# A change to a kernel

A Trainium2 kernel in raw Bass. Each change is traced through the code before it is run; then its result is given, and at the end why.

## The inputs

From the reference program:

~~~python
kernel_name = 'mk_perceiver_d1_seqx_r4_c2b384'
~~~

The reference program's inputs, by name, type and shape:

~~~text
x: float32 [32, 32, 256]
ctx_1024: float32 [32, 257, 256]
L0_xattn_Wq: float32 [256, 256]
L0_xattn_bq: float32 [256]
L0_xattn_Wk: float32 [256, 256]
L0_xattn_bk: float32 [256]
L0_xattn_Wv: float32 [256, 256]
L0_xattn_bv: float32 [256]
L0_attn_Wq: float32 [256, 1024]
L0_attn_Wk: float32 [256, 1024]
L0_attn_Wv: float32 [256, 1024]
L0_attn_Wo: float32 [1024, 256]
L0_attn_W_feat: float32 [64, 128]
L0_ffn_w1: float32 [1024, 256]
L0_ffn_w2: float32 [256, 1024]
~~~

## The kernel

This version passes the check below. Parts that the changes do not touch are left out, as marked.

~~~python
from contextlib import ExitStack
import concourse.bass as bass
import numpy as np
from concourse import mybir
F32 = mybir.dt.float32
F32R = mybir.dt.float32r
BF16 = mybir.dt.bfloat16
ALU = mybir.AluOpType
ACT = mybir.ActivationFunctionType
AX = mybir.AxisListType
P = 128
B, T, D = 32, 32, 256
L = 257
NG = B * T // P
BG = P // T
PT = 2 * T
DC = D // P
H, HD, NF = 16, 64, 128
E = H * HD
HALF_E = E // 2
PAIRS = H // 2
STEPS = 2 * PAIRS
HALF = NG // 2
TOK = HALF * P
VW = HD + 1
HID = 4 * D
HC = HID // P
LN_EPS, DEN_EPS, Q_EPS = 1e-5, 1e-6, 1e-5
ROUND = 12582912.0
CB = 3
def build(nc, x, ctx, ctxT, xWq, bq, xWk, bk, xWvT, bv, aWq, aWk, aWv, aWo, Wf, w1T, w2T,
          ident_d, mask_d, seq_d, out):
    with ExitStack() as stack:
        def sem(name):
            return stack.enter_context(nc.semaphore(name))
        def bank(name, shape, dt=F32):
            return stack.enter_context(nc.psum_tensor(name, shape, dt))
# ... lines 38 to 40 left out
            def __init__(self, at):
                self.at = at
            def take(self, name, shape, dt=F32):
                t = nc.alloc_sbuf_tensor_at(name, shape, dt, offset=self.at)
                self.at += (int(np.prod(shape[1:])) * size[dt] + 31) // 32 * 32
                return t
        keep = Region(base)
        res = keep.take("res", [P, NG, D])
# ... lines 49 to 51 left out
        w1q = keep.take("w1q", [P, DC, HID], BF16)
# ... lines 53 to 64 left out
        lnm = keep.take("lnm", [P, 3, NG, 2])
        lnv = keep.take("lnv", [P, 3, NG])
        lnr = keep.take("lnr", [P, 3, NG])
# ... lines 68 to 83 left out
        cT = [z.take(f"cT{i}", [P, DC, BG, L]) for i in range(CB)]
        cn = [z.take(f"cn{i}", [P, BG, 2, D]) for i in range(CB)]
# ... lines 86 to 96 left out
        w1_raw = z2.take("w1_raw", [P, DC, HID])
# ... lines 98 to 114 left out
        cl = z.take("cl", [P, NG, D])
        z.at = max(z.at, z2.at - 2 * size[F32] * 2 * HALF * PT)
        xn2 = [z.take(f"xn2_{i}", [P, D]) for i in range(2)]
# ... lines 118 to 134 left out
        top = max(z.at, z2.at, z3.at)
        assert top <= nc.sbuf_usable_end, (top, nc.sbuf_usable_end)
        b0, b1, b2, b3 = (bank(f"b{i}", [P, 512]) for i in range(4))
        b45 = bank("b45", [P, 2, 512])
        b67 = bank("b67", [P, 2, 512])
        b4, b5, b6, b7 = b45[:, 0, :], b45[:, 1, :], b67[:, 0, :], b67[:, 1, :]
        def qk_bank(j, m):
            return (b7, b6)[m][:, 0:D] if j < 2 else b7[:, m * D:(m + 1) * D]
        def proj_bank(s, t):
            return (b5, b7)[t] if s == 0 else (b0, b1)[t][:]
        ld_x = [sem(f"ld_x{i}") for i in range(3)]
        ld_m, ld_bq, ld_bk, ld_ident, ld_bv = (sem(n) for n in ("ld_m", "ld_bq", "ld_bk", "ld_ident", "ld_bv"))
        ld_c, ld_wv, ld_xwv, ld_w1, ld_w2, ld_qk, ld_wo, ld_cl = (
            sem(n) for n in ("ld_consts", "ld_wv", "ld_xwv", "ld_w1", "ld_w2",
                             "ld_qk", "ld_wo", "ld_cl"))
        ld_cT = [sem(f"ld_cT{i}") for i in range(CB)]
        ld_cn = [sem(f"ld_cn{i}") for i in range(CB)]
        stored = [sem(f"stored{i}") for i in range(2)]
        dve_step = sem("dve_step")
        setup_pool, setup_dve = sem("setup_pool"), sem("setup_dve")
        m_mm, m_h, m_l = sem("m_mm"), sem("m_h"), sem("m_l")
# ... lines 156 to 161 left out
        ln_rstd = [sem(f"ln_rstd{i}") for i in range(3)]
        ln_out = [sem(f"ln_out{i}") for i in range(3)]
        t_sum = sem("t_sum")
        xT_mm, xT_h, xT_l = sem("xT_mm"), sem("xT_h"), sem("xT_l")
# ... lines 166 to 169 left out
        wv_mm, x1_cp = sem("wv_mm"), sem("x1_cp")
        nT_mm, nT_h, nT_l = sem("nT_mm"), sem("nT_h"), sem("nT_l")
        v_mm, v_cp = sem("v_mm"), sem("v_cp")
        w_split = sem("w_split")
# ... lines 174 to 186 left out
        def _(sp):
            def load_ctx(g):
                if g >= CB:
                    sp.wait_ge(sc_mm, g - CB + 1)
                sp.dma_start(cT[g % CB][:], ctxT[:, BG * g:BG * (g + 1), :].rearrange(
                    "(c p) b k -> p c b k", p=P)).then_inc(ld_cT[g % CB], 16)
                if g >= CB:
                    sp.wait_ge(av_mm, g - CB + 1)
                sp.dma_start(cn[g % CB][:], ctx[BG * g:BG * (g + 1), 0:2 * P, :].rearrange(
                    "b (p c) d -> p b c d", c=2)).then_inc(ld_cn[g % CB], 16)
            def load_pair(p):
                for t, w in enumerate((aWq, aWk)):
                    sp.dma_start(wp_raw[:, t], w.rearrange("(c p) n -> p c n", p=P)[:, :, p * P:(p + 1) * P]
                                 ).then_inc(ld_qk, 16)
            def load_x(n, g0, g1):
                sp.dma_start(res[:, g0:g1, :], x.rearrange("(g p) d -> p g d", p=P)[:, g0:g1, :]).then_inc(ld_x[n], 16)
            load_x(0, 0, 2)
            sp.dma_start(xwk[:], xWk.rearrange("(c p) d -> p c d", p=P)).then_inc(ld_m, 16)
            load_x(1, 2, 4)
            load_ctx(0)
            load_x(2, 4, NG)
            load_ctx(1)
            sp.dma_start(wv_raw[:], aWv.rearrange("(c p) n -> p c n", p=P)).then_inc(ld_wv, 16)
            load_ctx(2)
            sp.dma_start(mask[:], mask_d).then_inc(ld_c, 16)
            sp.dma_start(feat[0:HD, :], Wf).then_inc(ld_c, 16)
            sp.dma_start(feat[HD:P, :], Wf).then_inc(ld_c, 16)
            for g in range(3, NG):
                if g == NG - 2:
                    load_pair(0)
                load_ctx(g)
            sp.wait_ge(av_cp, NG)
            sp.dma_start(w1_raw[:], w1T.rearrange("(c p) n -> p c n", p=P)).then_inc(ld_w1, 16)
            sp.dma_start(w2_raw[:], w2T.rearrange("(c p) n -> p c n", p=P)).then_inc(ld_w2, 16)
            sp.dma_start(wo[:], aWo.rearrange("(c p) n -> p c n", p=P)).then_inc(ld_wo, 16)
            for p in range(1, PAIRS):
                sp.wait_ge(w_split, p * 4)
                load_pair(p)
            outv = out.rearrange("(g p) d -> g p d", p=P)
            for g in range(NG):
                sp.wait_ge(fin_r, g + 1)
                sp.dma_start(outv[g], fin[g % 2][:]).then_inc(stored[g % 2], 16)
            for s in stored:
                sp.wait_ge(s, 16 * NG // 2)
        @block.gpsimd
        def _(pool):
            nc.gpsimd.memset(ones[:], 1.0).then_inc(setup_pool, 1)
            nc.gpsimd.memset(va[:, :, :, HD:VW], 1.0).then_inc(setup_pool, 1)
            def x_rstd(j):
                pool.wait_ge(ln_var[0], j + 1)
                nc.gpsimd.tensor_tensor(lnr[:, 0, 2 * j:2 * j + 2], lnv[:, 0, 2 * j:2 * j + 2],
                                        mh[:, 0:2], ALU.pow).then_inc(ln_rstd[0], 1)
            def add_bias(g):
                pool.wait_ge(ln_out[0], g + 1)
                if g == 0:
                    pool.wait_ge(ld_bv, 16)
                nc.gpsimd.tensor_tensor(res[:, g, :], res[:, g, :], bvb[:], ALU.add).then_inc(res_b, 1)
            def rstd(n, g):
                pool.wait_ge(ln_var[n], g + 1)
                nc.gpsimd.tensor_tensor(lnr[:, n, g:g + 1], lnv[:, n, g:g + 1], mh[:, 0:1],
                                        ALU.pow).then_inc(ln_rstd[n], 1)
            def x2_norm(g):
                pool.wait_ge(ln_rstd[1], g + 1)
                if g >= 2:
                    pool.wait_ge(nT_mm, g - 1)
                nc.gpsimd.tensor_scalar(xn2[g % 2][:], res[:, g, :], lnm[:, 1, g, 0:1], lnr[:, 1, g:g + 1],
                                        ALU.subtract, ALU.mult).then_inc(ln_out[1], 1)
            pool.wait_ge(setup_dve, 1)
            x_rstd(0)
            x_rstd(1)
            pool.wait_ge(ln_out[0], 4)
            pool.wait_ge(ld_xwv, 16)
            nc.gpsimd.tensor_copy(xwv_hi[:], xwv[:]).then_inc(split1, 1)
            pool.wait_ge(split1, 1)
            for c in range(DC):
                nc.gpsimd.tensor_tensor(xwv_lo[:, c], xwv[:, c], xwv_hi[:, c].bitcast(F32),
                                        ALU.subtract).then_inc(split1, 1)
            for g in range(3):
                add_bias(g)
            x_rstd(2)
            def split_pair(p, waits):
                if waits is not None:
                    pool.wait_ge(a_mm, waits)
                pool.wait_ge(ld_qk, p * 32 + 32)
                ones_c = ones[:].rearrange("p (c n) -> p c n", c=1).broadcast_to([P, DC, P])
                for t in range(2):
                    nc.gpsimd.tensor_tensor(wp_hi[:, t], wp_raw[:, t], ones_c, ALU.mult).then_inc(w_split, 1)
                for t in range(2):
                    pool.wait_ge(w_split, p * 4 + 1 + t)
                    nc.gpsimd.tensor_tensor(wp_lo[:, t], wp_raw[:, t], wp_hi[:, t].bitcast(F32),
                                            ALU.subtract).then_inc(w_split, 1)
            for g in range(NG):
                rstd(1, g)
                x2_norm(g)
                if g == 0:
                    add_bias(3)
                if g == 1:
                    x_rstd(3)
                if 2 <= g < 4:
                    add_bias(2 * g)
                    add_bias(2 * g + 1)
                if g == 4:
                    split_pair(0, None)
            def squares_low(s):
                for t in range(2):
                    pool.wait_ge(sq_f, 2 * s + t + 1)
                    pool.wait_ge(sq_h, 2 * s + t + 1)
                    if s >= 2:
                        pool.wait_ge(f_mm, 4 * (s - 2) + 2 * t + 2)
                    nc.gpsimd.tensor_tensor(sq_lo[s % 2][t][:], sq[s % 2][t][:], sq_hi[s % 2][t][:].bitcast(F32),
                                            ALU.subtract).then_inc(sq_l, 1)
            for s in range(STEPS):
                if s % 2 == 1 and s // 2 + 1 < PAIRS:
                    split_pair(s // 2 + 1, 2 * s + 2)
                squares_low(s)
            def quantise_w(n, raw, dst):
                nc.gpsimd.tensor_scalar(dst, raw, wsum[:, 6 + n:7 + n], None, ALU.is_lt).then_inc(w_low, 1)
                pool.wait_ge(w_low, 2 * n + 1)
                nc.gpsimd.tensor_scalar(raw, raw, wsum[:, 4 + n:5 + n], None, ALU.is_gt).then_inc(w_low, 1)
                pool.wait_ge(w_low, 2 * n + 2)
                nc.gpsimd.tensor_tensor(dst, raw, dst, ALU.subtract).then_inc(w_quant, 1)
            pool.wait_ge(w_half, 2)
            quantise_w(0, w1_raw[:].rearrange("p c n -> p (c n)"), w1q[:].rearrange("p c n -> p (c n)"))
            quantise_w(1, w2_raw[:].rearrange("p c n -> p (c n)"), w2q[:].rearrange("p c n -> p (c n)"))
            def round_a(g):
                pool.wait_ge(a_scale, g + 1)
                if g >= 1:
                    pool.wait_ge(aq_r, g)
                nc.gpsimd.tensor_scalar(xr3[:], xn3[:], qsc[:, 2, g:g + 1], ROUND, ALU.mult, ALU.add).then_inc(ar_r, 1)
            def round_h(g):
                pool.wait_ge(h_scale, g + 1)
                if g >= 1:
                    pool.wait_ge(hq_r, g)
                nc.gpsimd.tensor_scalar(hr[:], hid[g % 2][:], qsc[:, 6, g:g + 1], ROUND, ALU.mult,
                                        ALU.add).then_inc(hr_r, 1)
# ... lines 322 to 328 left out
        def _(act):
            def copy(dst, src):
                return nc.scalar.activation(dst, src, ACT.Copy)
            def xT(j):
                act.wait_ge(xT_mm, j + 1)
                if j >= 2:
                    act.wait_ge(qk_mm, 2 * j - 2)
                copy(xT_hi[:, :, (j % 2) * 2 * P:(j % 2 + 1) * 2 * P], b5.rearrange("p (c n) -> p c n", c=DC)
                     ).then_inc(xT_h, 1)
            def qk(j):
                at = (j % 2) * 2 * P
                for m in range(DC):
                    act.wait_ge(qk_mm, 2 * j + m + 1 if j < 2 else 2 * j + 2)
                    if j == 0 and m == 0:
                        act.wait_ge(u_cp, 1)
                    nc.scalar.activation(qkT[j // 2][:, m, at:at + 2 * P], qk_bank(j, m), ACT.Identity,
                                         bias=bqk[:, 2, m:m + 1]).then_inc(qk_cp, 1)
            def exp(g):
                act.wait_ge(sc_bias, g + 1)
                if g >= 2:
                    act.wait_ge(pT_mm, g - 1)
                    act.wait_ge(av_cp, g - 1)
                nc.scalar.activation(prob[g % 2][:, 0:L], b1[:, 0:L], ACT.Exp, bias=sm[:, 2, g:g + 1],
                                     accum_out=sm[:, 3, g:g + 1]).then_inc(sc_exp, 1)
            def pTc(g):
                act.wait_ge(pT_mm, g + 1)
                if g >= 1:
                    act.wait_ge(av_mm, g)
                copy(pT[:], b3[:, 0:2 * P]).then_inc(pT_cp, 1)
            def avT(g):
                act.wait_ge(avT_mm, g + 1)
                if g >= 1:
                    act.wait_ge(wv_mm, g)
                copy(avT_hi[:], b4[:, D:2 * D]).then_inc(avT_h, 1)
            def nT(g):
                act.wait_ge(nT_mm, g + 1)
                copy(nT_hi[:, :, g * P:(g + 1) * P], b0[:, D:2 * D]).then_inc(nT_h, 1)
            def vcopy(g, hh):
                act.wait_ge(v_mm, 2 * g + hh + 1)
                if g == 0:
                    act.wait_ge(setup_pool, 2)
                copy(va[:, g, hh * 8:hh * 8 + 8, 0:HD], (b2[:], b6)[hh].rearrange("p (h d) -> p h d", d=HD)
                     ).then_inc(v_cp, 1)
            def weight_sum(n, raw, junk_out, load):
                act.wait_ge(load, 16)
                nc.scalar.activation(junk_out, raw, ACT.Abs, accum_out=wsum[:, n:n + 1]).then_inc(w_sum, 1)
            def squares(s):
                for t in range(2):
                    act.wait_ge(a_mm, s * 2 + 1 + t)
                    if s >= 2:
                        act.wait_ge(sq_l, 2 * (s - 2) + t + 1)
                        act.wait_ge(f_mm, 4 * (s - 2) + 2 * t + 2)
                    nc.scalar.activation(sq[s % 2][t][:], proj_bank(s, t), ACT.Square).then_inc(sq_f, 1)
                    nc.scalar.activation(sq_hi[s % 2][t][:], proj_bank(s, t), ACT.Square).then_inc(sq_h, 1)
            def split_wv(hh):
                if hh == 0:
                    act.wait_ge(ld_wv, 16)
                cols = slice(HALF_E * hh, HALF_E * (hh + 1))
                copy(wv_hi[:, :, cols], wv_raw[:, :, cols]).then_inc(wv_h, 1)
            act.dma_start(xwq[:], xWq.rearrange("(c p) d -> p c d", p=P)).then_inc(ld_m, 16)
            act.dma_start(bqk[:, 0, :], bq).then_inc(ld_bq, 16)
            act.dma_start(ident[:], ident_d).then_inc(ld_ident, 16)
            act.dma_start(bqk[:, 1, :], bk).then_inc(ld_bk, 16)
            act.dma_start(xwv[:], xWvT.rearrange("(c p) d -> p c d", p=P)).then_inc(ld_xwv, 16)
            for b in range(BG):
                act.dma_start(cl[T * b:T * (b + 1), :, :], ctx[:, 2 * P, :].rearrange(
                    "(g b) d -> b g d", b=BG)[b:b + 1].broadcast_to([T, NG, D])).then_inc(ld_cl, 16)
            act.dma_start(bvb[:], bv.rearrange("(a d) -> a d", a=1).broadcast_to([P, D])).then_inc(ld_bv, 16)
            act.wait_ge(m_mm, 1)
            copy(m_hi[:], b4.rearrange("p (c d) -> p c d", c=DC)).then_inc(m_h, 1)
            xT(0)
            qk(0)
            xT(1)
            for i in range(NG + 2):
                if 0 <= i - 1 < NG:
                    avT(i - 1)
                if i < NG:
                    exp(i)
                if i == 0:
                    qk(1)
                if 0 <= i - 2 < NG:
                    vcopy(i - 2, 0)
                if i < NG:
                    pTc(i)
                if i == 0 or i == 1:
                    split_wv(i)
                if i == 1 or i == 3:
                    xT((i + 3) // 2)
                if i == 2 or i == 4:
                    qk((i + 2) // 2)
                if i == NG + 1:
                    squares(0)
                if 0 <= i - 2 < NG:
                    vcopy(i - 2, 1)
                if 0 <= i - 1 < NG:
                    nT(i - 1)
            weight_sum(0, w1_raw[:], w1q[:], ld_w1)
            def features(s):
                if s >= 2:
                    act.wait_ge(s_mm, s - 1)
                for t in range(2):
                    for a in range(2):
                        act.wait_ge(f_mm, 4 * s + 2 * t + a + 1)
                        nc.scalar.activation(phi[s % 2][t][a][:], (b2, b3)[a][:], ACT.Exp).then_inc(f_exp, 1)
            for i in range(1, STEPS + 1):
                if i < STEPS:
                    squares(i)
                features(i - 1)
                if i == 1:
                    weight_sum(1, w2_raw[:], w2q[:], ld_w2)
            def yTc(g):
                act.wait_ge(yT_mm, 2 * g + 1)
                if g >= 2:
                    act.wait_ge(o_mm, g - 1)
                copy(yT[g % 2][:, 0:4, :], b0[:]).then_inc(yT_a, 1)
            def cast_a(g):
# ... lines 445 to 486 left out
        def _(dve):
            count = [0]
            def link(ins):
                count[0] += 1
                ins.then_inc(dve_step, 1)
                dve.wait_ge(dve_step, count[0])
            def mark(ins):
                count[0] += 1
                ins.then_inc(dve_step, 1)
            def settle():
                dve.wait_ge(dve_step, count[0])
            def stats(n, g0, g1):
                for g in range(g0, g1):
                    mark(nc.vector.bn_stats(lns[:, n, g, :], res[:, g, :]))
                settle()
                for g in range(g0, g1):
                    mark(nc.vector.bn_aggr(lnm[:, n, g, :], lns[:, n, g, :]))
                settle()
                nc.vector.tensor_scalar(lnv[:, n, g0:g1], lnm[:, n, g0:g1, 1], LN_EPS, None,
                                        ALU.add).then_inc(ln_var[n], 1)
            def normalise(dst, n, g):
                dve.wait_ge(ln_rstd[n], g // 2 + 1 if n == 0 else g + 1)
                return nc.vector.tensor_scalar(dst, res[:, g, :], lnm[:, n, g, 0:1], lnr[:, n, g:g + 1],
                                               ALU.subtract, ALU.mult)
            def x_norm(g):
                if g >= HALF:
                    dve.wait_ge(xT_mm, (g - HALF) // 2 + 1)
                    dve.wait_ge(t_sum, g - HALF + 1)
                normalise(xn[:, g % HALF, :], 0, g).then_inc(ln_out[0], 1)
            def xT(j):
                dve.wait_ge(xT_h, j + 1)
                if j >= 2:
                    dve.wait_ge(qk_mm, 2 * j - 2)
                at = slice((j % 2) * 2 * P, (j % 2 + 1) * 2 * P)
                nc.vector.tensor_tensor(xT_lo[:, :, at], b5.rearrange("p (c n) -> p c n", c=DC),
                                        xT_hi[:, :, at].bitcast(F32), ALU.subtract).then_inc(xT_l, 1)
            def t_dot(g):
                dve.wait_ge(ln_out[0], g + 1)
                dve.wait_ge(xT_mm, g // 2 + 1)
                nc.vector.tensor_tensor_reduce(xn[:, g % HALF, :], xn[:, g % HALF, :], v1b[:, 0:D], 1.0, 0.0, ALU.mult,
                                               ALU.add, sm[:, 6, g:g + 1]).then_inc(t_sum, 1)
            def t_bias(j):
                t_dot(2 * j)
                t_dot(2 * j + 1)
                dve.wait_ge(t_sum, 2 * j + 2)
                link(nc.vector.tensor_scalar(sm[:, 5, 2 * j:2 * j + 2], sm[:, 6, 2 * j:2 * j + 2],
                                             v1b[:, D:D + 1], None, ALU.add))
            nc.vector.memset(mh[:], -0.5).then_inc(setup_dve, 1)
            nc.vector.memset(neg_half[:].bitcast(F32), -0.5).then_inc(setup_dve, 1)
            dve.wait_ge(ld_x[0], 16)
            stats(0, 0, 2)
            x_norm(0)
            x_norm(1)
            dve.wait_ge(ld_x[1], 16)
            stats(0, 2, 4)
            dve.wait_ge(m_h, 1)
            nc.vector.tensor_tensor(m_lo[:], b4.rearrange("p (c d) -> p c d", c=DC), m_hi[:].bitcast(F32),
                                    ALU.subtract).then_inc(m_l, 1)
            xT(0)
            x_norm(2)
# ... lines 547 to 555 left out
            def avT(g):
                dve.wait_ge(avT_h, g + 1)
                if g >= 1:
                    dve.wait_ge(wv_mm, g)
                nc.vector.tensor_tensor(avT_lo[:], b4[:, D:2 * D], avT_hi[:].bitcast(F32),
                                        ALU.subtract).then_inc(avT_l, 1)
            def softmax_bias(g):
                dve.wait_ge(sc_mm, g + 1)
                link(nc.vector.tensor_reduce(sm[:, 0, g:g + 1], b1[:, 0:L], AX.X, ALU.max))
                link(nc.vector.tensor_tensor(sm[:, 1, g:g + 1], sm[:, 0, g:g + 1], sm[:, 5, g:g + 1], ALU.add))
                nc.vector.tensor_tensor(sm[:, 2, g:g + 1], sm[:, 5, g:g + 1], sm[:, 1, g:g + 1],
                                        ALU.subtract).then_inc(sc_bias, 1)
            def avc(g):
                dve.wait_ge(av_mm, g + 1)
                if g >= 1:
                    dve.wait_ge(avT_mm, g)
                if g == 0:
                    dve.wait_ge(ld_cl, 16 * BG)
                nc.vector.scalar_tensor_tensor(out=av[:], in0=cl[:, g, :], scalar=prob[g % 2][:, L - 1:L],
                                               in1=b4[:, 0:D], op0=ALU.mult, op1=ALU.add).then_inc(av_cp, 1)
            def x1(g):
                dve.wait_ge(wv_mm, g + 1)
                dve.wait_ge(res_b, g + 1)
                nc.vector.scalar_tensor_tensor(out=res[:, g, :], in0=b0[:, 0:D], scalar=sm[:, 4, g:g + 1],
                                               in1=res[:, g, :], op0=ALU.mult, op1=ALU.add).then_inc(x1_cp, 1)
            def nT(g):
                dve.wait_ge(nT_h, g + 1)
                nc.vector.tensor_tensor(nT_lo[:, :, g * P:(g + 1) * P], b0[:, D:2 * D].rearrange("p (c n) -> p c n", c=DC),
                                        nT_hi[:, :, g * P:(g + 1) * P].bitcast(F32), ALU.subtract).then_inc(nT_l, 1)
            def inverse_sum(g):
                dve.wait_ge(sc_exp, g + 1)
                mark(nc.vector.reciprocal(sm[:, 4, g:g + 1], sm[:, 3, g:g + 1]))
            def weight_scales():
                dve.wait_ge(w_bc, 1)
                nc.vector.tensor_scalar(wsum[:, 2:4], b5[:, 508:510], 1.0 / (D * HID), Q_EPS, ALU.mult,
                                        ALU.max).then_inc(w_scale, 1)
                dve.wait_ge(w_scale, 1)
                for at, half in ((4, 0.5), (6, -0.5)):
                    nc.vector.tensor_scalar(wsum[:, at:at + 2], wsum[:, 2:4], half, None, ALU.mult).then_inc(w_half, 1)
            def copies(s):
                for t in range(2):
                    dve.wait_ge(sq_h, 2 * s + t + 1)
                    if s >= 2:
                        dve.wait_ge(f_mm, 4 * (s - 2) + 2 * t + 2)
                    nc.vector.tensor_copy(x_hi[s % 2][t][:], proj_bank(s, t)).then_inc(x_h, 1)
                    dve.wait_ge(x_h, 2 * s + t + 1)
                    nc.vector.tensor_tensor(x_lo[s % 2][t][:], proj_bank(s, t), x_hi[s % 2][t][:].bitcast(F32),
                                            ALU.subtract).then_inc(x_l, 1)
            def split_features():
                link(nc.vector.tensor_copy(feat_hi[:], feat[:]))
                mark(nc.vector.tensor_tensor(feat_lo[:], feat[:], feat_hi[:].bitcast(F32), ALU.subtract))
            def split_wv_low(hh, c):
                dve.wait_ge(wv_h, hh + 1)
                cols = slice(HALF_E * hh, HALF_E * (hh + 1))
                nc.vector.tensor_tensor(wv_lo[:, c, cols], wv_raw[:, c, cols], wv_hi[:, c, cols].bitcast(F32),
                                        ALU.subtract).then_inc(wv_l, 1)
            for i in range(NG + 2):
                if i < NG:
                    softmax_bias(i)
                if 0 <= i - 1 < NG:
                    avT(i - 1)
                if i == 0:
                    t_bias(1)
                    dve.wait_ge(ld_x[2], 16)
                    stats(0, 4, 6)
                if i == 1:
                    split_wv_low(0, 0)
                if i == 2:
                    split_wv_low(1, 0)
                    split_wv_low(1, 1)
                if i == 3:
                    x_norm(6)
                    x_norm(7)
                if i == 3 or i == 4:
                    t_bias(i - 1)
                if i < NG:
                    inverse_sum(i)
                if 0 <= i - 1 < NG:
                    settle()
                    x1(i - 1)
                    dve.wait_ge(x1_cp, i)
                    stats(1, i - 1, i)
                if i == 2:
                    stats(0, 6, 8)
                if i == 1 or i == 3:
                    xT((i + 3) // 2)
                if i < NG:
                    avc(i)
                if i == 0:
                    x_norm(4)
                    x_norm(5)
                if i == 1:
                    split_wv_low(0, 1)
                if i == 5:
                    nc.vector.tensor_copy(identb[:], ident[:]).then_inc(id_cp, 1)
                    dve.wait_ge(ld_c, 48)
                    split_features()
                if 0 <= i - 1 < NG:
                    nT(i - 1)
            def masked(s):
                dve.wait_ge(s_mm, s + 1)
                if s >= 2:
                    dve.wait_ge(n_mm, s - 1)
                nc.vector.tensor_tensor(
                    smk[s % 2][:], b45[:, s % 2, :].rearrange("p (g n) -> p g n", n=PT),
                    mask[:].rearrange("p (a n) -> p a n", a=1).broadcast_to([P, 2 * HALF, PT]),
                    ALU.mult).then_inc(s_mask, 1)
            def outputs(s):
                h, pair = s % 2, s // 2
# ... lines 665 to 670 left out
                dve.wait_ge(n_rden, s + 1)
                for a in range(2):
                    nc.vector.tensor_tensor(
                        y[:, HALF * h:HALF * (h + 1), pair * P + a * HD:pair * P + (a + 1) * HD], acc[:, a, :, 0:HD],
                        rden[:, h, HALF * a:HALF * (a + 1)].rearrange("p (g o) -> p g o", o=1).broadcast_to([P, HALF, HD]),
                        ALU.mult).then_inc(n_y, 1)
            copies(0)
            for i in range(1, STEPS):
                copies(i)
                if i == 2:
                    weight_scales()
                if i >= 2:
                    masked(i - 2)
                if i >= 3:
                    outputs(i - 3)
            def yTc(g):
                dve.wait_ge(yT_mm, 2 * g + 2)
                if g >= 2:
                    dve.wait_ge(o_mm, g - 1)
                nc.vector.tensor_copy(yT[g % 2][:, 4:8, :].rearrange("p c n -> p (c n)"), b1[:]).then_inc(yT_d, 1)
# ... lines 691 to 696 left out
            def x2(g):
                dve.wait_ge(o_mm, g + 1)
                nc.vector.tensor_tensor(res[:, g, :], b2[:, 0:D], res[:, g, :], ALU.add).then_inc(x2_cp, 1)
                dve.wait_ge(x2_cp, g + 1)
                stats(2, g, g + 1)
            def scales(k, n, g, ready):
# ... lines 703 to 705 left out
                nc.vector.tensor_scalar(qsc[:, k + 3, g:g + 1], qsc[:, k + 1, g:g + 1], wsum[:, 2 + n:3 + n],
                                        None, ALU.mult).then_inc(out_scale[n], 1)
            def quant_a(g):
                if g >= 1:
                    dve.wait_ge(ar_r, g)
                normalise(xn3[:], 2, g).then_inc(ln_out[2], 1)
                dve.wait_ge(ln_out[2], g + 1)
                link(nc.vector.tensor_reduce(qsc[:, 0, g:g + 1], xn3[:], AX.X, ALU.max, apply_absolute_value=True))
                scales(0, 0, g, a_scale)
# ... lines 715 to 719 left out
            def final(g):
# ... lines 721 to 724 left out
                nc.vector.scalar_tensor_tensor(out=fin[g % 2][:], in0=b7[:, 0:D], scalar=qsc[:, 7, g:g + 1],
                                               in1=res[:, g, :], op0=ALU.mult, op1=ALU.add).then_inc(fin_r, 1)
            for i in range(NG + 4):
                if 0 <= i - 4 < NG:
# ... lines 729 to 738 left out
        def _(pe):
            def three(acc, l_hi, l_lo, r_hi, r_lo, first, last):
                pe.matmul(acc, l_hi, r_lo, start=first, stop=False)
                pe.matmul(acc, l_lo, r_hi, start=False, stop=False)
                return pe.matmul(acc, l_hi, r_hi, start=False, stop=last)
            def warm(n):
                for _ in range(n):
                    pe.matmul(b1[:, 0:P], ones[:], ones[:], start=True, stop=True)
# ... lines 747 to 761 left out
            def bias_v1():
                pe.wait_ge(ld_bk, 16)
                for c in range(DC):
                    pe.matmul(b3[:, 0:D], bqk[:, 1, c:c + 1].broadcast_to([P, P]), xwq[:, c, :],
                              start=(c == 0), stop=(c == DC - 1))
                for c in range(DC):
                    mm = pe.matmul(b3[:, D:D + 2], bqk[:, 1, c:c + 1].broadcast_to([P, P]),
                                   bqk[:, 0, c:c + 1].broadcast_to([P, 2]), start=(c == 0), stop=(c == DC - 1))
                mm.then_inc(v1_mm, 1)
            def xT(j):
                pe.wait_ge(ln_out[0], 2 * j + 2)
                if j == 0:
                    pe.wait_ge(ld_ident, 16)
                if j >= 1:
                    pe.wait_ge(xT_l, j)
                for k in range(2):
                    for c in range(DC):
                        mm = pe.transpose(b5[:, c * D + k * P:c * D + (k + 1) * P],
                                          xn[:, (2 * j + k) % HALF, c * P:(c + 1) * P], ident[:])
                mm.then_inc(xT_mm, 1)
            def qk(j):
                pe.wait_ge(xT_l, j + 1)
                if j == 0:
                    pe.wait_ge(m_l, 1)
                if j >= 1:
                    pe.wait_ge(qk_cp, 2 * j)
                at = slice((j % 2) * 2 * P, (j % 2 + 1) * 2 * P)
                for m in range(DC):
                    for c in range(DC):
                        mm = three(qk_bank(j, m), m_hi[:, c, m * P:(m + 1) * P], m_lo[:, c, m * P:(m + 1) * P],
                                   xT_hi[:, c, at], xT_lo[:, c, at], c == 0, c == DC - 1)
                    mm.then_inc(qk_mm, 1)
            def scores(g):
                if g % 2 == 0:
                    pe.wait_ge(qk_cp, g + 2)
                pe.wait_ge(ld_cT[g % CB], 16 * (g // CB + 1))
                if g >= 1:
                    pe.wait_ge(sc_exp, g)
                for c in range(DC):
                    for b in range(BG):
                        at = (g % HALF) * P + T * b
                        mm = pe.matmul(b1[T * b:T * (b + 1), 0:L], qkT[g // HALF][:, c, at:at + T],
                                       cT[g % CB][:, c, b, :], start=(c == 0), stop=(c == DC - 1))
                mm.then_inc(sc_mm, 1)
            def pTt(g):
                pe.wait_ge(sc_exp, g + 1)
                if g >= 1:
                    pe.wait_ge(pT_cp, g)
                for c in range(2):
                    mm = pe.transpose(b3[:, c * P:(c + 1) * P], prob[g % 2][:, c:2 * P:2], ident[:])
                mm.then_inc(pT_mm, 1)
            def avm(g):
                pe.wait_ge(pT_cp, g + 1)
                pe.wait_ge(ld_cn[g % CB], 16 * (g // CB + 1))
                if g >= 1:
                    pe.wait_ge(av_cp, g)
                for c in range(2):
                    for b in range(BG):
                        mm = pe.matmul(b4[T * b:T * (b + 1), 0:D], pT[:, c, T * b:T * (b + 1)],
                                       cn[g % CB][:, b, c, :], start=(c == 0), stop=(c == 1))
                mm.then_inc(av_mm, 1)
            def avTt(g):
                pe.wait_ge(av_cp, g + 1)
                if g >= 1:
                    pe.wait_ge(avT_l, g)
                for c in range(DC):
                    mm = pe.transpose(b4[:, D + c * P:D + (c + 1) * P], av[:, c * P:(c + 1) * P], ident[:])
                mm.then_inc(avT_mm, 1)
            def wv(g):
                pe.wait_ge(avT_l, g + 1)
                if g == 0:
                    pe.wait_ge(split1, 3)
                if g >= 1:
                    pe.wait_ge(x1_cp, g)
                for c in range(DC):
                    mm = three(b0[:, 0:D], avT_hi[:, c, :], avT_lo[:, c, :], xwv_hi[:, c, :], xwv_lo[:, c, :],
                               c == 0, c == DC - 1)
                mm.then_inc(wv_mm, 1)
            def nT(g):
                pe.wait_ge(ln_out[1], g + 1)
                if g >= 1:
                    pe.wait_ge(nT_l, g)
                for c in range(DC):
                    mm = pe.transpose(b0[:, D + c * P:D + (c + 1) * P], xn2[g % 2][:, c * P:(c + 1) * P], ident[:])
                mm.then_inc(nT_mm, 1)
            def values(g, hh):
                pe.wait_ge(nT_l, g + 1)
                if g == 0:
                    pe.wait_ge(wv_l, 2 * hh + 2)
                    pe.wait_ge((u_cp, qk_cp)[hh], (1, 4)[hh])
                if g >= 1:
                    pe.wait_ge(v_cp, 2 * g + hh - 1)
                for c in range(DC):
                    mm = three((b2[:], b6)[hh], nT_hi[:, c, g * P:(g + 1) * P], nT_lo[:, c, g * P:(g + 1) * P],
                               wv_hi[:, c, 512 * hh:512 * (hh + 1)], wv_lo[:, c, 512 * hh:512 * (hh + 1)],
                               c == 0, c == DC - 1)
                mm.then_inc(v_mm, 1)
            def project(s, h, ts=(0, 1)):
                for t in ts:
                    for c in range(DC):
                        mm = three(proj_bank(s, t), wp_hi[:, t, c, :], wp_lo[:, t, c, :],
                                   nT_hi[:, c, TOK * h:TOK * (h + 1)], nT_lo[:, c, TOK * h:TOK * (h + 1)],
                                   c == 0, c == DC - 1)
                    mm.then_inc(a_mm, 1)
            xT(0)
            bias_u()
            warm(4)
            qk(0)
            bias_v1()
            xT(1)
            for i in range(NG + 2):
                if i < NG:
                    scores(i)
                if i == 0:
                    qk(1)
                if 0 <= i - 1 < NG:
                    avTt(i - 1)
                if 0 <= i - 2 < NG:
                    values(i - 2, 0)
                if 0 <= i - 1 < NG:
                    wv(i - 1)
                if i == 1 or i == 3:
                    xT((i + 3) // 2)
                if i == 2 or i == 4:
                    qk((i + 2) // 2)
                if i < NG:
                    pTt(i)
                if 0 <= i - 2 < NG:
                    values(i - 2, 1)
                if i == NG:
                    pe.wait_ge(w_split, 4)
                    pe.wait_ge(xT_l, 4)
                    project(0, 0, (0,))
                if i < NG:
                    avm(i)
                if 0 <= i - 1 < NG:
                    nT(i - 1)
                if i == NG:
                    pe.wait_ge(qk_cp, 8)
                    project(0, 0, (1,))
            def exponents(s, t):
                h = s % 2
                pe.wait_ge(x_l, 2 * s + t + 1)
                pe.wait_ge(sq_l, 2 * s + t + 1)
                terms = ((feat_hi, x_hi[h][t]), (feat_lo, x_hi[h][t]), (feat_hi, x_lo[h][t]),
                         (neg_half, sq_hi[h][t]), (neg_half, sq_lo[h][t]))
                for n, (w, v) in enumerate(terms):
                    for a in range(2):
                        if n == 0 and 4 * s + 2 * t + a >= 2:
                            pe.wait_ge(f_exp, 4 * s + 2 * t + a - 1)
                        rows = slice(HD * a, HD * (a + 1))
                        mm = pe.matmul((b2, b3)[a][:], w[rows, :], v[rows, :], start=(n == 0), stop=(n == 4))
                        if n == 4:
                            mm.then_inc(f_mm, 1)
# ... lines 916 to 932 left out
                for g in range(HALF):
                    for b, a in ((0, 0), (1, 1), (0, 1), (1, 0)):
                        keys = slice(PT * b, PT * (b + 1))
                        mm = pe.matmul(b67[keys, a, g * VW:(g + 1) * VW], smk[h][keys, a * HALF + g, :],
                                       va[keys, HALF * h + g, pair * 2 + a, :], start=True, stop=True)
                mm.then_inc(n_mm, 1)
            project(1, 1)
            pe.wait_ge(v_cp, 2 * NG - 1)
            exponents(0, 0)
            exponents(0, 1)
            for i in range(2, STEPS):
                if i % 2 == 0:
                    pe.wait_ge(w_split, 2 * i + 4)
                pe.wait_ge(x_l, 2 * i)
                pe.wait_ge(sq_h, 2 * i)
                project(i, i % 2)
                if i == 2:
                    pe.wait_ge(w_sum, 2)
                    pe.matmul(b5[:, 508:510], ones[:], wsum[:, 0:2], start=True, stop=True).then_inc(w_bc, 1)
                exponents(i - 1, 0)
                if i == 3:
                    pe.wait_ge(w_scale, 1)
                attention(i - 2)
# ... lines 956 to 975 left out
            def project_out(g):
                pe.wait_ge(yT_a, g + 1)
                pe.wait_ge(yT_d, g + 1)
                if g == 0:
                    pe.wait_ge(ld_wo, 16)
                if g >= 1:
                    pe.wait_ge(x2_cp, g)
# ... lines 983 to 1031 left out
def kernel(**inputs):
# ... lines 1033 to 1035 left out
    ctx = a["ctx_1024"]
# ... lines 1037 to 1051 left out
    for name, v in data.items():
        v = np.ascontiguousarray(v)
        arrays[f"in_{name}"] = v
        args[name] = nc.dram_tensor(f"in_{name}", v.shape, F32, kind="ExternalInput").ap()
    args["out"] = nc.dram_tensor("out", (B * T, D), F32, kind="ExternalOutput").ap()
# ... lines 1057 to 1060 left out
~~~

## The check

Each version is built for the chip and then run in the instruction-level simulator with its race detector on. The run must end, and the outputs must be finite and agree with the reference within bounds. A version can fail by a data race, a semaphore race, a deadlock, NaN or inf, wrong values, a read of memory that it has not written, or a refusal by the build. The simulator fills memory that was never written with NaN and refuses most reads of bytes that still belong to an earlier tile. The race detector takes semaphore waits and drains, with what follows from them, as order. Queue order serves between TensorE's matmuls and transposes, except in the row-tile case below; on another engine it does not order a compute instruction's write after an earlier compute instruction's read, whatever the distance. It also counts as data races, when nothing orders them, two engines on one PSUM bank and 32-partition quadrant, reads included; two matmuls from different row tiles of one tiling mode into one bank and quadrant; and two Pool instructions in which different Q7 cores both read or both write the same 16 partitions, the cores being counted from each operand's start partition. A wait on an engine's compute instruction covers its earlier compute instructions. Most reads of SBUF or PSUM bytes last written under another tensor's name are refused, padding included.

## Change 1, to the kernel above

~~~diff
--- before.py
+++ after.py
@@ -138,15 +138,20 @@
         b45 = bank("b45", [P, 2, 512])
         b67 = bank("b67", [P, 2, 512])
         b4, b5, b6, b7 = b45[:, 0, :], b45[:, 1, :], b67[:, 0, :], b67[:, 1, :]
+        def load_last(eng, b, g0, g1):
+            eng.dma_start(cl[T * b:T * (b + 1), g0:g1, :], ctx[:, 2 * P, :].rearrange(
+                "(g b) d -> b g d", b=BG)[b:b + 1, g0:g1].broadcast_to([T, g1 - g0, D])
+                ).then_inc(ld_cl[g0 // 2], 16)
         def qk_bank(j, m):
             return (b7, b6)[m][:, 0:D] if j < 2 else b7[:, m * D:(m + 1) * D]
         def proj_bank(s, t):
             return (b5, b7)[t] if s == 0 else (b0, b1)[t][:]
         ld_x = [sem(f"ld_x{i}") for i in range(3)]
+        ld_cl = [sem(f"ld_cl{i}") for i in range(2)]
         ld_m, ld_bq, ld_bk, ld_ident, ld_bv = (sem(n) for n in ("ld_m", "ld_bq", "ld_bk", "ld_ident", "ld_bv"))
-        ld_c, ld_wv, ld_xwv, ld_w1, ld_w2, ld_qk, ld_wo, ld_cl = (
+        ld_c, ld_wv, ld_xwv, ld_w1, ld_w2, ld_qk, ld_wo = (
             sem(n) for n in ("ld_consts", "ld_wv", "ld_xwv", "ld_w1", "ld_w2",
-                             "ld_qk", "ld_wo", "ld_cl"))
+                             "ld_qk", "ld_wo"))
         ld_cT = [sem(f"ld_cT{i}") for i in range(CB)]
         ld_cn = [sem(f"ld_cn{i}") for i in range(CB)]
         stored = [sem(f"stored{i}") for i in range(2)]
@@ -204,10 +209,17 @@
             sp.dma_start(xwk[:], xWk.rearrange("(c p) d -> p c d", p=P)).then_inc(ld_m, 16)
             load_x(1, 2, 4)
             load_ctx(0)
+            sp.dma_start(cT[1][:], ctxT[:, BG:2 * BG, :].rearrange("(c p) b k -> p c b k", p=P)).then_inc(ld_cT[1], 16)
             load_x(2, 4, NG)
-            load_ctx(1)
+            sp.dma_start(cn[1][:], ctx[BG:2 * BG, 0:2 * P, :].rearrange("b (p c) d -> p b c d", c=2)
+                         ).then_inc(ld_cn[1], 16)
+            sp.dma_start(cT[2][:], ctxT[:, 2 * BG:3 * BG, :].rearrange("(c p) b k -> p c b k", p=P)
+                         ).then_inc(ld_cT[2], 16)
             sp.dma_start(wv_raw[:], aWv.rearrange("(c p) n -> p c n", p=P)).then_inc(ld_wv, 16)
-            load_ctx(2)
+            sp.dma_start(cn[2][:], ctx[2 * BG:3 * BG, 0:2 * P, :].rearrange("b (p c) d -> p b c d", c=2)
+                         ).then_inc(ld_cn[2], 16)
+            for b in range(BG):
+                load_last(sp, b, 2, NG)
             sp.dma_start(mask[:], mask_d).then_inc(ld_c, 16)
             sp.dma_start(feat[0:HD, :], Wf).then_inc(ld_c, 16)
             sp.dma_start(feat[HD:P, :], Wf).then_inc(ld_c, 16)
@@ -245,12 +257,6 @@
                 pool.wait_ge(ln_var[n], g + 1)
                 nc.gpsimd.tensor_tensor(lnr[:, n, g:g + 1], lnv[:, n, g:g + 1], mh[:, 0:1],
                                         ALU.pow).then_inc(ln_rstd[n], 1)
-            def x2_norm(g):
-                pool.wait_ge(ln_rstd[1], g + 1)
-                if g >= 2:
-                    pool.wait_ge(nT_mm, g - 1)
-                nc.gpsimd.tensor_scalar(xn2[g % 2][:], res[:, g, :], lnm[:, 1, g, 0:1], lnr[:, 1, g:g + 1],
-                                        ALU.subtract, ALU.mult).then_inc(ln_out[1], 1)
             pool.wait_ge(setup_dve, 1)
             x_rstd(0)
             x_rstd(1)
@@ -277,10 +283,9 @@
                                             ALU.subtract).then_inc(w_split, 1)
             for g in range(NG):
                 rstd(1, g)
-                x2_norm(g)
                 if g == 0:
                     add_bias(3)
-                if g == 1:
+                if g == 2:
                     x_rstd(3)
                 if 2 <= g < 4:
                     add_bias(2 * g)
@@ -372,8 +377,8 @@
             def weight_sum(n, raw, junk_out, load):
                 act.wait_ge(load, 16)
                 nc.scalar.activation(junk_out, raw, ACT.Abs, accum_out=wsum[:, n:n + 1]).then_inc(w_sum, 1)
-            def squares(s):
-                for t in range(2):
+            def squares(s, *ts):
+                for t in ts or (0, 1):
                     act.wait_ge(a_mm, s * 2 + 1 + t)
                     if s >= 2:
                         act.wait_ge(sq_l, 2 * (s - 2) + t + 1)
@@ -391,38 +396,39 @@
             act.dma_start(bqk[:, 1, :], bk).then_inc(ld_bk, 16)
             act.dma_start(xwv[:], xWvT.rearrange("(c p) d -> p c d", p=P)).then_inc(ld_xwv, 16)
             for b in range(BG):
-                act.dma_start(cl[T * b:T * (b + 1), :, :], ctx[:, 2 * P, :].rearrange(
-                    "(g b) d -> b g d", b=BG)[b:b + 1].broadcast_to([T, NG, D])).then_inc(ld_cl, 16)
+                load_last(act, b, 0, 2)
             act.dma_start(bvb[:], bv.rearrange("(a d) -> a d", a=1).broadcast_to([P, D])).then_inc(ld_bv, 16)
             act.wait_ge(m_mm, 1)
             copy(m_hi[:], b4.rearrange("p (c d) -> p c d", c=DC)).then_inc(m_h, 1)
             xT(0)
             qk(0)
             xT(1)
-            for i in range(NG + 2):
+            for i in range(NG + 3):
+                if i == NG + 1:
+                    squares(0, 0)
                 if 0 <= i - 1 < NG:
                     avT(i - 1)
+                if 0 <= i - 2 < NG:
+                    nT(i - 2)
                 if i < NG:
                     exp(i)
                 if i == 0:
                     qk(1)
-                if 0 <= i - 2 < NG:
-                    vcopy(i - 2, 0)
+                if 0 <= i - 3 < NG:
+                    vcopy(i - 3, 0)
                 if i < NG:
                     pTc(i)
-                if i == 0 or i == 1:
-                    split_wv(i)
-                if i == 1 or i == 3:
-                    xT((i + 3) // 2)
+                if i == 2:
+                    split_wv(0)
+                    split_wv(1)
                 if i == 2 or i == 4:
-                    qk((i + 2) // 2)
+                    xT((i + 2) // 2)
+                if i == 3 or i == 5:
+                    qk((i + 1) // 2)
                 if i == NG + 1:
-                    squares(0)
-                if 0 <= i - 2 < NG:
-                    vcopy(i - 2, 1)
-                if 0 <= i - 1 < NG:
-                    nT(i - 1)
-            weight_sum(0, w1_raw[:], w1q[:], ld_w1)
+                    squares(0, 1)
+                if 0 <= i - 3 < NG:
+                    vcopy(i - 3, 1)
             def features(s):
                 if s >= 2:
                     act.wait_ge(s_mm, s - 1)
@@ -435,6 +441,8 @@
                     squares(i)
                 features(i - 1)
                 if i == 1:
+                    weight_sum(0, w1_raw[:], w1q[:], ld_w1)
+                if i == 2:
                     weight_sum(1, w2_raw[:], w2q[:], ld_w2)
             def yTc(g):
                 act.wait_ge(yT_mm, 2 * g + 1)
@@ -569,8 +577,8 @@
                 dve.wait_ge(av_mm, g + 1)
                 if g >= 1:
                     dve.wait_ge(avT_mm, g)
-                if g == 0:
-                    dve.wait_ge(ld_cl, 16 * BG)
+                if g == 0 or g == 2:
+                    dve.wait_ge(ld_cl[g // 2], 16 * BG)
                 nc.vector.scalar_tensor_tensor(out=av[:], in0=cl[:, g, :], scalar=prob[g % 2][:, L - 1:L],
                                                in1=b4[:, 0:D], op0=ALU.mult, op1=ALU.add).then_inc(av_cp, 1)
             def x1(g):
@@ -578,6 +586,10 @@
                 dve.wait_ge(res_b, g + 1)
                 nc.vector.scalar_tensor_tensor(out=res[:, g, :], in0=b0[:, 0:D], scalar=sm[:, 4, g:g + 1],
                                                in1=res[:, g, :], op0=ALU.mult, op1=ALU.add).then_inc(x1_cp, 1)
+            def x2_norm(g):
+                if g >= 2:
+                    dve.wait_ge(nT_mm, g - 1)
+                normalise(xn2[g % 2][:], 1, g).then_inc(ln_out[1], 1)
             def nT(g):
                 dve.wait_ge(nT_h, g + 1)
                 nc.vector.tensor_tensor(nT_lo[:, :, g * P:(g + 1) * P], b0[:, D:2 * D].rearrange("p (c n) -> p c n", c=DC),
@@ -592,8 +604,8 @@
                 dve.wait_ge(w_scale, 1)
                 for at, half in ((4, 0.5), (6, -0.5)):
                     nc.vector.tensor_scalar(wsum[:, at:at + 2], wsum[:, 2:4], half, None, ALU.mult).then_inc(w_half, 1)
-            def copies(s):
-                for t in range(2):
+            def copies(s, *ts):
+                for t in ts or (0, 1):
                     dve.wait_ge(sq_h, 2 * s + t + 1)
                     if s >= 2:
                         dve.wait_ge(f_mm, 4 * (s - 2) + 2 * t + 2)
@@ -609,25 +621,25 @@
                 cols = slice(HALF_E * hh, HALF_E * (hh + 1))
                 nc.vector.tensor_tensor(wv_lo[:, c, cols], wv_raw[:, c, cols], wv_hi[:, c, cols].bitcast(F32),
                                         ALU.subtract).then_inc(wv_l, 1)
-            for i in range(NG + 2):
+            for i in range(NG + 3):
+                if i == NG + 1:
+                    copies(0, 0)
                 if i < NG:
                     softmax_bias(i)
                 if 0 <= i - 1 < NG:
                     avT(i - 1)
+                if 0 <= i - 2 < NG:
+                    nT(i - 2)
                 if i == 0:
                     t_bias(1)
-                    dve.wait_ge(ld_x[2], 16)
-                    stats(0, 4, 6)
-                if i == 1:
-                    split_wv_low(0, 0)
-                if i == 2:
+                if i == 3:
                     split_wv_low(1, 0)
                     split_wv_low(1, 1)
-                if i == 3:
+                if i == 4:
                     x_norm(6)
                     x_norm(7)
-                if i == 3 or i == 4:
-                    t_bias(i - 1)
+                if i == 5:
+                    t_bias(3)
                 if i < NG:
                     inverse_sum(i)
                 if 0 <= i - 1 < NG:
@@ -635,23 +647,29 @@
                     x1(i - 1)
                     dve.wait_ge(x1_cp, i)
                     stats(1, i - 1, i)
-                if i == 2:
-                    stats(0, 6, 8)
-                if i == 1 or i == 3:
-                    xT((i + 3) // 2)
+                    x2_norm(i - 1)
+                if i == 2 or i == 4:
+                    xT((i + 2) // 2)
                 if i < NG:
                     avc(i)
                 if i == 0:
+                    dve.wait_ge(ld_x[2], 16)
+                    stats(0, 4, 6)
+                if i == 1:
                     x_norm(4)
                     x_norm(5)
-                if i == 1:
+                if i == 2:
+                    split_wv_low(0, 0)
                     split_wv_low(0, 1)
-                if i == 5:
+                if i == 3:
+                    t_bias(2)
+                    stats(0, 6, 8)
+                if i == 6:
                     nc.vector.tensor_copy(identb[:], ident[:]).then_inc(id_cp, 1)
                     dve.wait_ge(ld_c, 48)
                     split_features()
-                if 0 <= i - 1 < NG:
-                    nT(i - 1)
+                if i == NG + 1:
+                    copies(0, 1)
             def masked(s):
                 dve.wait_ge(s_mm, s + 1)
                 if s >= 2:
@@ -674,10 +692,9 @@
                         y[:, HALF * h:HALF * (h + 1), pair * P + a * HD:pair * P + (a + 1) * HD], acc[:, a, :, 0:HD],
                         rden[:, h, HALF * a:HALF * (a + 1)].rearrange("p (g o) -> p g o", o=1).broadcast_to([P, HALF, HD]),
                         ALU.mult).then_inc(n_y, 1)
-            copies(0)
             for i in range(1, STEPS):
                 copies(i)
-                if i == 2:
+                if i == 3:
                     weight_scales()
                 if i >= 2:
                     masked(i - 2)
@@ -869,36 +886,36 @@
             qk(0)
             bias_v1()
             xT(1)
-            for i in range(NG + 2):
+            for i in range(NG + 3):
                 if i < NG:
                     scores(i)
                 if i == 0:
                     qk(1)
+                if i == NG + 1:
+                    pe.wait_ge(w_split, 4)
+                    pe.wait_ge(xT_l, 4)
+                    project(0, 0, (0,))
                 if 0 <= i - 1 < NG:
                     avTt(i - 1)
                 if 0 <= i - 2 < NG:
-                    values(i - 2, 0)
+                    nT(i - 2)
+                if 0 <= i - 3 < NG:
+                    values(i - 3, 0)
                 if 0 <= i - 1 < NG:
                     wv(i - 1)
-                if i == 1 or i == 3:
-                    xT((i + 3) // 2)
                 if i == 2 or i == 4:
-                    qk((i + 2) // 2)
+                    xT((i + 2) // 2)
+                if i == 3 or i == 5:
+                    qk((i + 1) // 2)
                 if i < NG:
                     pTt(i)
-                if 0 <= i - 2 < NG:
-                    values(i - 2, 1)
-                if i == NG:
-                    pe.wait_ge(w_split, 4)
-                    pe.wait_ge(xT_l, 4)
-                    project(0, 0, (0,))
-                if i < NG:
-                    avm(i)
-                if 0 <= i - 1 < NG:
-                    nT(i - 1)
-                if i == NG:
+                if i == NG + 1:
                     pe.wait_ge(qk_cp, 8)
                     project(0, 0, (1,))
+                if 0 <= i - 3 < NG:
+                    values(i - 3, 1)
+                if i < NG:
+                    avm(i)
             def exponents(s, t):
                 h = s % 2
                 pe.wait_ge(x_l, 2 * s + t + 1)
@@ -936,9 +953,9 @@
                         mm = pe.matmul(b67[keys, a, g * VW:(g + 1) * VW], smk[h][keys, a * HALF + g, :],
                                        va[keys, HALF * h + g, pair * 2 + a, :], start=True, stop=True)
                 mm.then_inc(n_mm, 1)
-            project(1, 1)
             pe.wait_ge(v_cp, 2 * NG - 1)
             exponents(0, 0)
+            project(1, 1)
             exponents(0, 1)
             for i in range(2, STEPS):
                 if i % 2 == 0:
@@ -946,7 +963,7 @@
                 pe.wait_ge(x_l, 2 * i)
                 pe.wait_ge(sq_h, 2 * i)
                 project(i, i % 2)
-                if i == 2:
+                if i == 3:
                     pe.wait_ge(w_sum, 2)
                     pe.matmul(b5[:, 508:510], ones[:], wsum[:, 0:2], start=True, stop=True).then_inc(w_bc, 1)
                 exponents(i - 1, 0)
~~~

### Trace

1. Hunks in order.
- `load_last` and `ld_cl[0..1]`: `cl` is loaded in two group ranges, 0:2 and 2:8, each with its own semaphore.
- SP: loads of `cT`/`cn` 1 and 2 are unrolled and interleaved; four `load_last(sp, b, 2, NG)` are added.
- Pool: `x2_norm` is removed; `x_rstd(3)` moves from g=1 to g=2.
- ACT: `squares` takes a `t` list; the loop has 11 trips; `nT(i-2)` moves to the top after `avT(i-1)`; `vcopy` lags by 3; `split_wv`, `xT`, `qk` move; `weight_sum(0)` moves after `features(0)`, `weight_sum(1)` after `features(1)`.
- DVE: `avc` waits on the split `ld_cl`; `x2_norm` arrives; `nT(i-2)` comes right after `avT(i-1)`; `copies(0)` is split; `x_norm`, `t_bias`, `stats`, `split_wv_low` and `xT` move; `weight_scales` at i=3.
- PE: 11 trips; `nT(i-2)` now stands before `wv(i-1)`; `values` lags by 3; `project(0,0)` moves to i=9; `project(1,1)` follows `exponents(0,0)`; `w_bc` at i=3.

2. `cl` loads. `load_last(act, b, 0, 2)` increments `ld_cl[0]` four times, total 64 = 16·BG. The SP ones use `ld_cl[2 // 2]` = `ld_cl[1]`, also 64. `avc(0)` waits on index 0, `avc(2)` on index 1, each for 64. Groups 0 and 1 come from the first range, 2 to 7 from the second. Both waits demand the whole total, so no partial completion can meet them.

3. SP context loads. `ld_cT[1]`, `ld_cT[2]`, `ld_cn[1]` and `ld_cn[2]` each get one increment of 16, as `load_ctx(1)` and `load_ctx(2)` gave. The slices `BG:2*BG` and `2*BG:3*BG` match g=1 and g=2. The counts that `scores` and `avm` wait for hold.

4. `x2_norm` on DVE. It calls `normalise(xn2[g % 2][:], 1, g)`, which waits `ln_rstd[1]` ≥ g+1; Pool's `rstd(1, g)` supplies it after `ln_var[1]`, which `stats(1, i-1, i)` raises just before. For g=2, at i=3, `nT_mm` ≥ 1 comes from PE `nT(0)` at i=2. The slot reuse is covered by that wait.

5. Does the Pool order stall DVE? `x1(4)` at DVE i=5 needs `res_b` 5. Pool g=2 runs `rstd(1,2)` (DVE i=3), `x_rstd(3)` (needs `ln_var[0]` 4, from `stats(0,6,8)` at the end of DVE i=3), then `add_bias(4)` and `add_bias(5)`. `x_norm(6)` and `x_norm(7)` at i=4 then find `ln_rstd[0]` 4, and `add_bias(6)`, `add_bias(7)` follow at Pool g=3. No cycle arises.

6. The xT/qk pipeline. `x_norm(4)`, `x_norm(5)` at DVE i=1 raise `ln_out[0]` to 6; PE `xT(2)` at i=2, ACT and DVE `xT(2)` at i=2, PE and ACT `qk(2)` at i=3. `scores(4)` at i=4 needs `qk_cp` 6, and gets it. `t_bias(2)` at DVE i=3 precedes `softmax_bias(4)`; `t_bias(3)` at i=5 precedes `softmax_bias(6)`. These all line up.

7. Bank b0 is shared: `wv(g)` writes `b0[:, 0:D]`, `nT(g)` transposes into `b0[:, D:2 * D]`, ACT and DVE `nT` read that second half, and DVE `x1` reads the first. Are all pairs ordered? PE `nT(g)` waits `ln_out[1]` ≥ g+1, which follows `x1(g)`. That covers `x1` against the transposes.

8. Next pair: ACT and DVE reads of `nT(i-2)` against the PE write of `wv(i-1)`. Before the change PE ran `values(i-2, 0)` ahead of `wv(i-1)`, and its `pe.wait_ge(nT_l, g + 1)` meant `nT_l` ≥ i-1, so both readers of group i-2 were done. Now the call is `values(i-3, 0)`, whose wait is `nT_l` ≥ i-2: one group too early.

9. Run i=2. PE: `scores(2)`, `avTt(1)`, `nT(0)` (raises `nT_mm` to 1), no `values`, then `wv(1)`. The waits of `wv(1)` are `avT_l` ≥ 2 and `x1_cp` ≥ 1; the `split1` wait belongs to g=0. `x1_cp` 1 comes from DVE i=1. `avT_l` 2 comes from DVE `avT(1)`.

10. Does `avT_l` 2 cover the readers? DVE i=2 runs `softmax_bias(2)`, `avT(1)`, then `nT(0)`: the increment lies before the b0 read. ACT i=2 runs `avT(1)`, then `nT(0)`: `avT_h` 2 also lies before ACT's b0 read. A wait covers earlier instructions, not these later ones. PE's own `pe.wait_ge(nT_l, g)` in `nT(0)` is skipped for g=0.

11. So once DVE raises `avT_l` to 2, PE may issue `wv(1)` into b0 while ACT executes `copy(nT_hi[...], b0[:, D:2 * D])` and DVE waits on `nT_h` to read b0 too. The columns differ, but the Trainium skill's PSUM page says that two engines in one bank and quadrant collide at disjoint columns as well, and that hardware does not arbitrate. All 128 partitions are touched on both sides, so every quadrant is shared.

12. Middle trip, i=5: `wv(4)` waits `avT_l` 5, `x1_cp` 4; `values(2, 0)` gave `nT_l` 3; PE `nT(3)` also only gave `nT_l` 3. The reads of `nT(3)` end at `nT_l` 4, unwaited. The gap repeats through i=8 (`wv(7)` against `nT(6)`); at i=9 there is no `wv`.

13. Other banks. b4: `avm(i)` follows `wv(i-1)`, which waited for `avT_l` i, so the `avT` reads are over. b5: `project(0, 0, (0,))` waits `xT_l` 4. b7: `qk_cp` 8 precedes the t=1 projection. b2 and b6: the `v_cp` waits in `values` still name the preceding copy.

14. Tail. ACT `squares(0, 0)` at i=9 waits `a_mm` 1, which PE raises at the top of i=9; DVE `copies(0, 0)` follows `sq_h` 1. `w_bc` waits `w_sum` 2, and ACT's second `weight_sum` is after `features(1)`, fed by `exponents(1, ·)`. The `attention` lines are partly left out, so their b45 accesses are not judged. No cycle appears in printed lines.

15. Weighing: the missing order on b0 stands from i=2 on, structural and independent of timing. Nothing printed stops the kernel earlier, and no build rule is broken. The forecast is a data race: PE's `wv(i-1)` against the ACT and DVE `nT(i-2)` reads of b0.

Verdict before the run: it fails with a data race (chance of passing: 4 in 100).

### Result

The version failed with a data race.

~~~text
PsumBankConflict: PSUM bank conflict (core 0): PE WRITE(b0) and the earlier DVE READ(b0) both use PSUM bank 0, partitions 0-31, and nothing orders them: the earlier instruction is DVE instruction #59 and engine PE is only synchronized with DVE instructions through #58.
Prior Instruction I-1300 : DVE TensorTensor wait:S[nT_h]>=1 out=[dt.float32r@nT_lo_51_set:[[2048, 128], [1024, 2], [1, 128]]] in=[dt.float32@b0_set+256:[[512, 128], [1, 256]], dt.float32@nT_hi_50_set:[[2048, 128], [1024, 2], [1, 128]]] op=AluOpType.subtract  update:S[nT_l]++1
Current Instruction I-2267 :  PE Matmult wait:S[x1_cp]>=1 out=[dt.float32@b0_set:[[512, 128], [1, 256]]] in=[dt.float32r@xwv_lo_139_set:[[512, 128], [1, 256]], dt.float32r@avT_hi_141_set:[[256, 128], [1, 128]]] start_tensor_calc=True stop_tensor_calc=False tile_size=(128, 128) tile_position=(0, 0) 
~~~

## Trying a fix

Steps 8 to 12 found it: DVE instruction #59 is `nT(0)`'s subtract, raising `nT_l` to 1, and I-2267 is the first matmul of `wv(1)`, holding only `x1_cp` 1. `wv(g)` must itself wait for `nT_l` g; that keeps `nT` early and `values` late.

~~~diff
--- before.py
+++ after.py
@@ -851,4 +851,5 @@
                 if g >= 1:
                     pe.wait_ge(x1_cp, g)
+                    pe.wait_ge(nT_l, g)
                 for c in range(DC):
                     mm = three(b0[:, 0:D], avT_hi[:, c, :], avT_lo[:, c, :], xwv_hi[:, c, :], xwv_lo[:, c, :],
~~~

`nT_l` g follows DVE's read for group g-1, and through `nT_h` ACT's read as well, so both precede `wv(g)` on every trip. PE issues `nT(g-1)` earlier in that trip, and neither reader needs `wv_mm` g+1 first, so no cycle arises. No count or space changes. The risk left is a second fault in the moved tail: earlier `squares(0, 0)` and `copies(0, 0)` against left-out SBUF overlaps, or the left-out `attention` lines. Chance of passing: 85 in 100.

The patched version passed the check.

The run confirms that no fault the checker knows is left; the patched version was not run on a chip. The patch cures the fault; in return `wv(g)`, and the PE work queued behind it, now waits for the b0 reads of `nT(g-1)`. The same wait could stand in the PE loop just before `wv(i - 1)`. "holding only `x1_cp` 1" is false: `pe.wait_ge(avT_l, g + 1)` also makes `wv(1)` wait for `avT_l` 2.

## Why change 1 failed

The checker's rule decides: two engines on one PSUM bank and quadrant need an order, even at disjoint columns. The Trainium skill's PSUM page states the same of the hardware. Before the change, the `nT_l` wait in `values(i - 2, 0)`, ahead of `wv(i - 1)`, supplied it, and so did the `avT_l` wait of `wv(i - 1)` itself, since DVE then ran `nT(i - 2)` before `avT(i - 1)`; the change took away both. A chip would be harmed whenever the accesses overlap, since that page reports wrong data from colliding reads.

The trace in hindsight. The forecast was right, and steps 8 to 11 decided it.

The ACT read that step 11 adds is not in the message. By the code it is likewise unordered, as ACT `nT(0)` follows the `avT_h` increment.

Step 14 leaves the accesses in `attention` unjudged because those lines are left out. The pass of the patched version shows only that the checker found nothing further there, including in the moved tail and the Pool order of step 5.

To carry over. When a software-pipelined loop delays one stage, list every wait in the moved call and every other instruction that relied on it. For a PSUM bank that several engines use, check that any two accesses by different engines to the same bank and 32-partition quadrant, reads included, are ordered, directly or through other waits, even where their columns differ.
